# A change to a kernel

A Trainium2 kernel in raw Bass. Each change is traced through the code before it is run; then its result is given, and at the end why.

## The inputs

From the reference program:

~~~python
kernel_name = 'mk_recurrent_d2_jaxref_r8_93f330'
~~~

The reference program's inputs, by name, type and shape:

~~~text
L0_attn_x: float32 [32, 256, 128]
L0_attn_ln1_g: float32 [2, 128]
L0_attn_ln1_b: float32 [2, 128]
L0_attn_ln2_g: float32 [2, 128]
L0_attn_ln2_b: float32 [2, 128]
L0_attn_wq: float32 [2, 128, 128]
L0_attn_bq: float32 [2, 128]
L0_attn_wk: float32 [2, 128, 128]
L0_attn_bk: float32 [2, 128]
L0_attn_wv: float32 [2, 128, 128]
L0_attn_bv: float32 [2, 128]
L0_attn_wo: float32 [2, 128, 128]
L0_attn_w1: float32 [2, 128, 512]
L0_attn_b1: float32 [2, 512]
L0_attn_w2: float32 [2, 512, 128]
L0_ffn_router_w: float32 [64, 128]
L0_ffn_w_gate: float32 [64, 128, 96]
L0_ffn_w_up: float32 [64, 128, 96]
L0_ffn_w_down: float32 [64, 96, 128]
L0_ffn_ws_gate_up: float32 [128, 192]
L0_ffn_ws_down: float32 [96, 128]
L1_attn_Wq: float32 [128, 128]
L1_attn_bq: float32 [128]
L1_attn_Wk: float32 [2, 128, 128]
L1_attn_bk: float32 [2, 128]
L1_attn_Wv: float32 [2, 128, 128]
L1_attn_bv: float32 [2, 128]
L1_attn_Wo: float32 [128, 128]
L1_attn_bo: float32 [128]
L1_attn_ln_g: float32 [128]
L1_attn_ln_b: float32 [128]
L1_ffn_gate_w: float32 [128, 32]
L1_ffn_shared_gate_w: float32 [128, 256]
L1_ffn_shared_up_w: float32 [128, 256]
L1_ffn_shared_down_w: float32 [256, 128]
L1_ffn_routed_gate_w: float32 [32, 128, 256]
L1_ffn_routed_up_w: float32 [32, 128, 256]
L1_ffn_routed_down_w: float32 [32, 256, 128]
~~~

## The kernel

This version passes the check below. Parts that the changes do not touch are left out, as marked.

~~~python
from contextlib import ExitStack
import concourse.bass as bass
from concourse import mybir
F32 = mybir.dt.float32
BF16 = mybir.dt.bfloat16
I32 = mybir.dt.int32
U32 = mybir.dt.uint32
ALU = mybir.AluOpType
ACT = mybir.ActivationFunctionType
X_AXIS = mybir.AxisListType.X
P = 128
C = 128
B = 32
S = 256
TOK = B * S
NT = TOK // P
TPU = S // P
HALF = B // 2
# ... lines 19 to 24 left out
E1, F1 = 32, 256
# ... lines 26 to 28 left out
EPT = E0 // HALF
SORTED_TILES = NT + E1
# ... lines 31 to 37 left out
C_ID, C_BLK, C_TRI, C_IOTA, C_TOKV, C_ONE, C_P = 0, 128, 256, 384, 416, 480, 608
# ... lines 39 to 42 left out
def mixed_layers(nc, x, w0, cols, rows, rot, cst, ws, wsd, we0, wd0, w1, we1, out):
# ... lines 44 to 50 left out
    with ctx:
# ... lines 52 to 57 left out
        ps = ctx.enter_context(nc.psum_tensor("ps", [P, 8, 512], F32))
        X = sb("X", [P, NT, C])
        big = sb("big", [P, E1 * 768])
        words = big[0:E0, 0:TOK // 16]
        WE1 = big[:, :].rearrange("p (e f) -> p e f", e=E1)
        W0 = sb("W0", [P, DEPTH, 1536])
        def early(shape):
            return carve(big[:, :], early_at, shape)
        def late(shape):
            return carve(W0[:, :, :].rearrange("p d n -> p (d n)"), late_at, shape)
        early_at, late_at = [TOK // 16], [0]
        def carve(room, at, shape):
            n = 1
            for d in shape[1:]:
                n *= d
            at[0] += n
            assert at[0] <= room.shape[1]
            ap = room[0:shape[0], at[0] - n:at[0]]
            if len(shape) == 3:
                return ap.rearrange("p (a b) -> p a b", a=shape[1])
            if len(shape) == 4:
                return ap.rearrange("p (a b c) -> p a b c", a=shape[1], b=shape[2])
            return ap
# ... lines 81 to 84 left out
        CST = sb("CST", [P, NCST])
        TRI = sb("TRI", [P, P], BF16)
        ONES = sb("ONES", [P, P], BF16)
# ... lines 88 to 96 left out
        FR = HALF + HALF
# ... lines 98 to 114 left out
        pb = [ps[:, n, :] for n in range(8)]
# ... lines 116 to 121 left out
        att = sb("att", [P, 2, TPU, C])
# ... lines 123 to 127 left out
        ident = CST[:, C_ID:C_ID + P]
        def col(l, c):
            return COL[:, l * NCOL + c:l * NCOL + c + 1]
        def tiles(i, g):
            return bass.ds(TPU * i + HT * g, TPU)
        def x_tile(i, g, t):
            return X[:, TPU * i + HT * g + t, :]
        def z_transposes(pe, out, src, g):
            for t in range(TPU):
                last = pe.transpose(out[:, t * P:(t + 1) * P], src[:, g, t, :], ident)
# ... lines 138 to 146 left out
        z2 = att
# ... lines 148 to 177 left out
        EP = EPT // 2
# ... lines 179 to 186 left out
        N_W = P // 16
        N_Z = SORTED_TILES // HALF
        PICK = 9
        KEYS = PICK + 5
        def layers():
# ... lines 192 to 205 left out
            with nc.Block() as block:
                @block.sync
                def _(sp):
# ... lines 209 to 232 left out
                    def zeros(n):
                        if n:
                            sp.wait_ge(zeroed, 16 * n)
                        sp.dma_start(srt_t[:, bass.ds(N_Z * n, N_Z), :],
                                     zero[:, :].unsqueeze(1).to_broadcast([P, N_Z, ROWW])).then_inc(zeroed, 16)
                    def gates(i):
                        sp.dma_start(wg[:, :, :], we0[bass.ds(EPT * i, EPT), :, :].rearrange("e p f -> p e f"))\
                          .then_inc(wg_in, 16)
                    def downs(i):
                        sp.dma_start(wdn[:, :, :], wd0[bass.ds(EPT * i, EPT), :, :].rearrange("e p f -> p e f"))\
# ... lines 243 to 276 left out
                def _(pool):
# ... lines 278 to 337 left out
                    def gathers(i):
# ... lines 339 to 346 left out
                        for j in range(EP):
                            at = EP * i + j
                            pool.indirect_dma_start(out=xe[i % 2][:, j, :], out_offset=None, in_=xw[:, :],
                                                    in_offset=bass.IndirectOffsetOnAxis(ap=gidx[:, at:at + 1], axis=0),
                                                    bounds_check=TOK - 1).then_inc(rows_in[j], 16)
                    def scatter(i, n):
                        half = slice(n % 2 * CAP, (n % 2 + 1) * CAP)
                        at = EPT * i + n
# ... lines 355 to 360 left out
                        pool.indirect_dma_start(out=ffn0[:, :],
                                                out_offset=bass.IndirectOffsetOnAxis(ap=sidx[:, at:at + 1], axis=0),
# ... lines 363 to 392 left out
                    for n in range(HALF):
# ... lines 394 to 400 left out
                        if n == PICK:
                            pool.wait_ge(ld_late, 48)
                            for m in range(NP // C):
                                pool.tensor_tensor(W1[:, m * C:(m + 1) * C], W1[:, m * C:(m + 1) * C], ident, ALU.add)
# ... lines 405 to 415 left out
                def _(pe):
                    def turn1(f, k):
                        pe.wait_ge(s["z1"], f + 1)
                        for t in range(2 * TPU):
                            last = pe.transpose(pb[6 + k][:, t * P:(t + 1) * P], z1[k][:, t, :], ident)
# ... lines 421 to 427 left out
                    def token_words(n):
                        pe.wait_ge(s["key"], n + 1)
                        pairs = len(routed(n))
                        for k in range(pairs):
                            for g in range(2):
                                for t in range(TPU):
                                    at = ((g * pairs + k) * TPU + t) * N_W
                                    last = pe.matmul(pb[7][0:E0, at:at + N_W], kk[:, k, TPU * g + t, :], SUM[:, :],
# ... lines 436 to 442 left out
                    def expert_rows(i):
                        for j in range(EP):
                            pe.wait_ge(rows_in[j], 16 * (i + 1))
                            last = pe.transpose(pb[6][:, j * P:(j + 1) * P], xe[i % 2][:, j, 0:C], ident)
# ... lines 447 to 456 left out
                    def expert_turn(i):
                        pe.wait_ge(s["eh"], i + 1)
                        for j in range(EP):
                            last = pe.transpose(pb[7][0:F0, j * P:(j + 1) * P], he[:, j, :], ident)
# ... lines 461 to 476 left out
                    def shared_turn(n):
                        pe.wait_ge(s["hs"], 2 * n + 2)
                        for t in range(2 * TPU):
                            last = pe.transpose(pb[7][0:F0, t * P:(t + 1) * P], hs[:, t, :], ident)
# ... lines 481 to 499 left out
                    def turn2(p, g):
                        pe.wait_ge(s["z2"], 2 * p + g + 1)
                        for t in range(TPU):
                            last = pe.transpose(pb[6][:, g * S + t * P:g * S + (t + 1) * P], z2[:, g, t, :], ident)
# ... lines 504 to 533 left out
                    def prob_turn(n, g, heads=(0, 1)):
                        for h in heads:
                            pe.wait_ge(s["probs"], HEADS * (2 * n + g) + h + 1)
                            for t in range(TPU):
                                for k in range(TPU):
                                    last = pe.transpose(pb[2 * g + h][:, k * S + t * P:k * S + (t + 1) * P],
                                                        pr[:, g, h, t, k * P:(k + 1) * P], ident)
# ... lines 541 to 550 left out
                    def project(n, g):
                        pe.wait_ge(s["attT"], 2 * n + g + 1)
                        for t in range(TPU):
                            for h in range(HEADS):
                                d = slice(h * DH, (h + 1) * DH)
                                last = pe.matmul(pb[2 * g + h][:, (1 - h) * S + t * C:(1 - h) * S + (t + 1) * C],
                                                 attT[d, g, t * P:(t + 1) * P], attention_weights(n)[3][d, :],
                                                 start=True, stop=True)
                        last.then_inc(s["wo"], 1)
                    def step(n):
# ... lines 561 to 606 left out
                        project(n, 0)
                        project(n, 1)
# ... lines 609 to 625 left out
                        if n == KEYS:
                            pe.wait_ge(s["firsts"], 1)
                            for h in range(2):
                                last = pe.matmul(pb[6][h * CAP:(h + 1) * CAP, 0:E0], lst[:, :], ident[0:E0, 0:E0],
                                                 start=True, stop=True)
                            last.then_inc(s["turned"], 1)
                    def step_late(n):
                        att, p, i = n < FR, n - 1, n - HALF
                        if att:
# ... lines 635 to 642 left out
                        if att:
# ... lines 644 to 650 left out
                        if att:
# ... lines 652 to 656 left out
                        if att:
# ... lines 658 to 665 left out
                        if att:
                            prob_turn(n, 0, [0])
                        hidden_out(p, 1, [0])
                        if att:
# ... lines 670 to 674 left out
                        if att:
# ... lines 676 to 678 left out
                            project(n, 0)
                        hidden_out(p, 1, [1])
                        if att and not last:
# ... lines 682 to 685 left out
                            project(n, 1)
                            expert_down(i)
                        if last:
                            project(n, 1)
# ... lines 690 to 703 left out
                def _(act):
                    def front(f, k):
                        act.wait_ge(s["zT1"], f + 1)
                        act.activation(ring[:, f % RING, :], pb[6 + k], ACT.Identity, bias=one[:, 0:1]).then_inc(s["xl1"], 1)
# ... lines 708 to 762 left out
                    def expert_out(i):
# ... lines 764 to 766 left out
                        for n in range(EPT):
                            half = slice(n % 2 * CAP, (n % 2 + 1) * CAP)
                            at = EPT * i + C + n
                            last = act.activation(ye[i % 2][half, n // 2, :], pb[7][half, n // 2 * C:(n // 2 + 1) * C],
                                                  ACT.Identity, scale=xe[i % 2][half, n // 2, at:at + 1])
# ... lines 772 to 781 left out
                    def affine2(p, g):
                        act.wait_ge(s["zT2"], 2 * p + g + 1)
                        act.activation(zT2[:, g, :], pb[6][:, g * S:(g + 1) * S], ACT.Identity, bias=col(p // HALF, B2),
# ... lines 785 to 820 left out
                    def step_late(n):
                        att, p, i = n < FR, n - 1, n - HALF
# ... lines 823 to 827 left out
                        if att:
# ... lines 829 to 837 left out
                        elif att:
# ... lines 839 to 860 left out
                def _(dve):
# ... lines 862 to 926 left out
                    def shared_products(n, g):
                        dve.wait_ge(s["sg"], 2 * n + g + 1)
                        for t in range(TPU):
                            at = TPU * g + t
                            last = dve.scalar_tensor_tensor(hs[:, at, :], pb[6 + g][:, t * 2 * F0 + F0:(t + 1) * 2 * F0],
                                                            root[:, n, at:at + 1], hs[:, at, :], ALU.mult, ALU.mult)
# ... lines 933 to 985 left out
                    def search(n, k):
                        at = 4 * (n - PICK) + k
                        if at == 0:
                            word_values()
                        elif 1 <= at <= 8:
                            first_words(at - 1, at)
                        elif at == 9:
                            cut(4, True)
                        elif at == 10:
                            joined(3.0, 16)
                        elif 11 <= at <= 14:
                            first_parts(2 * (at - 11), 2 * (at - 11) + 2)
                        elif at == 15:
                            cut(1, False)
                        elif at == 16:
                            joined(4.0, 1)
                        elif 17 <= at <= 20:
                            first_parts(2 * (at - 17), 2 * (at - 17) + 2)
                        elif at == 21:
# ... lines 1005 to 1072 left out
                    def result(p, g):
                        if g == 0 and p < HALF:
                            dve.wait_ge(xn_out[p % 2], xn_sent(p))
                        dve.wait_ge(s["y"], 2 * p + g + 1)
                        dve.tensor_tensor(X[:, tiles(p % HALF, g), :], by_tile(pb[4 + g][:, 0:S]), R[:, g, :, :],
                                          ALU.add).then_inc(s["xout"], 1)
# ... lines 1079 to 1088 left out
                    def step(n):
# ... lines 1090 to 1110 left out
                        if ffn:
                            result(p, 0)
                        turned(n, 1, [1])
                        attended(n, 0)
                        if ffn:
                            result(p, 1)
# ... lines 1117 to 1139 left out
                    def step_late(n):
                        att, p, i = n < FR, n - 1, n - HALF
                        if att:
# ... lines 1143 to 1152 left out
                        result(p, 0)
                        if att:
# ... lines 1155 to 1159 left out
                        result(p, 1)
                        if att:
# ... lines 1162 to 1178 left out
                    dve.tensor_scalar(W0[:, 0, 1024:1536], W0[:, 0, 1024:1536], 1.0 / GELU, None, ALU.mult)
                    dve.wait_ge(ld_w, 48)
                    dve.tensor_copy(SUM[:, :], CST[:, C_SUM:C_SUM + P // 16])
                    dve.tensor_copy(TRI[:, :], CST[:, C_TRI:C_TRI + P])
                    dve.tensor_copy(ONES[:, :], CST[:, C_ONE:C_ONE + P])
                    dve.wait_ge(s["z1"], 1)
                    stats(0, rows_of)
                    for n in range(HALF):
                        step(n)
                    rows_ahead(HALF)
                    z1_ahead(HALF)
                    for n in range(HALF, FR + 1):
                        step_late(n)
        layers()
        TE = sb("TE", [1, SORTED_TILES // IN_FLIGHT + 1, 2 * IN_FLIGHT], I32)
        PT = 2 * TPU
        W_WO, W_GATE, W_SG, W_SU, W_SD = 640, 768, 800, 1056, 1312
        we1_in, table_ready = sem("mx_we1"), sem("mx_table_ready")
        def stage3(block):
# ... lines 1198 to 1204 stand in the diff
            rb = [late([P, 2, TPU * ROWW]).rearrange("p g (t c) -> p g t c", t=TPU),
                  sb("rb", [P, 2, TPU * ROWW])[:, :, :].rearrange("p g (t c) -> p g t c", t=TPU)]
            n2, rn = late([P, 2, NG]), late([P, 2, NG])
            st, mv = (late([P, 2, TPU * n]).rearrange("p g (t n) -> p g t n", t=TPU) for n in (6, 2))
            ve, nm, rs, nr = (late([P, 2, TPU]) for _ in range(4))
            stA, mvA = late([P, PT, 6]), late([P, PT, 2])
            veA, nmA, rsA, nrA, th, sc, sl, eid = (late([P, PT]) for _ in range(8))
            tef = late([P, 1])
            ca = [late([P, E1]) for _ in range(2)]
            end = [late([P, E1]) for _ in range(2)]
            end_of, new, dg, base, pages = (late([P, E1]) for _ in range(5))
            need = sb("mx_need", [P, E1])
            cnt = sb("mx_cnt", [P, HALF])
            ci = [sb(f"mx_ci{m}", [P, E1], I32) for m in range(2)]
            lr = [WS[:, n * PT * E1:(n + 1) * PT * E1].rearrange("p (t e) -> p t e", t=PT) for n in range(2)]
            far = late([P, PT, E1])
            m8 = sb("mx_m8", [P, PT, 8])
            i8 = sb("mx_i8", [P, PT, 8], U32)
            oh = sb("mx_oh", [P, 2, PT, E1], BF16)
            ix = [sb(f"ix{m}", [P, PT], I32) for m in range(2)]
            carrier = sb("carrier1", [P, 4])
            qkp = [sb(f"qkp{g}", [P, TPU, 3 * C]) for g in range(2)]
            sqb = [pr[:, g, :, :, :].rearrange("p a b c -> p (a b c)")[:, 0:TPU * 3 * C] for g in range(2)]
            vv = [pT[:, g, :, :, :].rearrange("p a b c -> p (a b c)")[:, 0:TPU * 2 * C]
# ... lines 1229 to 1237 stand in the diff
            st0 = [qk[:, g, 1, C:2 * C] for g in range(2)]
            z2 = v
            ls, lb = (COL[:, DEPTH * NCOL + n:DEPTH * NCOL + n + 1] for n in range(2))
            b_qk = ROW[:, 0:3 * C]
            b_parts = sb("mx_b_parts", [P, 3 * C], BF16)
            b_left = pr[:, 0, 0, :, :].rearrange("p a b -> p (a b)")[:, 0:3 * C]
            b_part = pr[:, 0, 1, :, :].rearrange("p a b -> p (a b)")[:, 0:3 * C // 2].bitcast(BF16)
            b_v0, b_v1, b_o = (ROW[:, n * C:(n + 1) * C].unsqueeze(1).to_broadcast([P, TPU, C])
                               for n in (3, 4, 5))
            pb = [ps[:, n, :] for n in range(8)]
            half, other = slice(0, S), slice(S, 2 * S)
            logit_bank = pb[7][:, S:S + PT * E1].rearrange("p (t e) -> p t e", t=PT)
            rank_bank = pb[6][:, S:S + PT * E1].rearrange("p (t e) -> p t e", t=PT)
            count_bank = pb[6][:, S + PT * E1:S + PT * E1 + E1]
            x1_flat = X[:, :, :].rearrange("p t c -> p (t c)")
            def pair_tiles(i):
                return bass.ds(PT * i, PT)
            class Step:
                def __init__(self, i, m, r):
# ... lines 1257 to 1259 left out
                    self.turn = not known or -1 <= i <= HALF - 2
                    self.begin = not known or 0 <= i < HALF
                    self.cont = not known or 1 <= i <= HALF
                    self.end = not known or i >= 2
# ... lines 1264 to 1268 left out
                for i in range(-2, 4):
                    step(Step(i, i % 2, i // 2))
                for i in range(4, HALF + 2):
                    step(Step(i, i % 2, i // 2))
            @block.sync
            def _(sp):
                def load(j, m):
                    sp.dma_start(xi[m], x_t[:, pair_tiles(j), :]).then_inc(ld[m], 16)
                    sp.dma_start(gv[m], ffn0_t[:, pair_tiles(j), :]).then_inc(ld[m], 16)
                def rows(k):
                    m = k.m
                    if k.placed_ahead(0):
                        for g in range(2):
                            sp.wait_ge(placed[m][g], 16 * TPU * k.ahead[0])
                    sp.dma_start(rb[m][:, :, :, R_X1:R_S1].rearrange("p g t c -> p (g t) c"),
                                 X[:, pair_tiles(k.i), :]).then_inc(row_in[m], 16)
                def step(k):
                    i = k.i
                    if k.rows:
                        sp.wait_ge(s["x1"], i + 3)
# ... lines 1289 to 1294 stand in the diff
                for j in range(2):
                    load(j, j)
                steps(sp, step)
                sp.wait_ge(we1_in, 16 * HALF)
                for m in range(2):
                    sp.wait_ge(row_in[m], 8 * HALF)
                    for g in range(2):
                        sp.wait_ge(placed[m][g], 8 * TPU * HALF)
            @block.gpsimd
            def _(pool):
                pool.memset(carrier[:, :], 0.0)
                for m in range(2):
                    pool.memset(rb[m][:, :, :, R_KEY:R_X1], 0.0)
                pool.drain()
                def power(a, b, c, d, mean_var, part, n, done):
                    pool.tensor_tensor(a, mean_var[:, :, 1], EPS4[:, 0:a.shape[1]], ALU.add)
                    pool.tensor_scalar(b, mean_var[:, :, 0], -1.0, None, ALU.mult).then_inc(part, 1)
                    pool.wait_ge(part, 2 * n + 1)
                    pool.tensor_tensor(c, a, MHALF4[:, 0:a.shape[1]], ALU.pow).then_inc(part, 1)
                    pool.wait_ge(part, 2 * n + 2)
                    pool.tensor_tensor(d, b, c, ALU.mult).then_inc(done, 1)
                def rstd(p, g):
                    pool.wait_ge(s["stats"], 2 * p + g + 1)
                    power(ve[:, g, :], nm[:, g, :], rs[:, g, :], nr[:, g, :], mv[:, g, :, :], s["pw"], 2 * p + g, s["rstd"])
                def rstd_rows(j):
                    pool.wait_ge(s["statsA"], j + 1)
                    if not isinstance(j, int) or j:
                        pool.wait_ge(s["zA"], j)
                    power(veA, nmA, rsA, nrA, mvA, s["pwA"], j, s["rstdA"])
                def residual(j, m):
                    pool.wait_ge(s["gsil"], j + 1)
                    pool.wait_ge(s["top"], j - 1)
                    pool.tensor_tensor(gv[m], gv[m], X[:, pair_tiles(j), :], ALU.mult).then_inc(s["xm"], 1)
                    pool.wait_ge(s["xm"], j + 1)
                    pool.tensor_tensor(carrier[:, 0:1], carrier[:, 2:3], carrier[:, 3:4], ALU.add)
                    pool.tensor_tensor(X[:, pair_tiles(j), :], gv[m], xi[m], ALU.add).then_inc(s["x1"], 1)
                def key(k):
# ... lines 1332 to 1335 left out
                    pool.tensor_copy(rb[m][:, :, :, R_KEY].rearrange("p g t -> p (g t)"),
                                     CST[:, bass.ds(C_TOKV + PT * (k.i - 1), PT)])
                def place(k, g):
# ... lines 1339 to 1341 left out
                    pool.wait_ge(s["xs"], p + 1)
# ... lines 1343 to 1345 left out
                    for t in range(TPU):
                        pool.indirect_dma_start(out=srt[:, :],
                                                out_offset=bass.IndirectOffsetOnAxis(
                                                    ap=ix[m][:, TPU * g + t:TPU * g + t + 1], axis=0),
                                                in_=rb[m][:, g, t, :], in_offset=None,
                                                bounds_check=SORTED_TILES * P - 1).then_inc(placed[m][g], 16)
                def step(k):
                    if k.end:
# ... lines 1354 to 1356 left out
                    if k.cont:
                        key(k)
                    if k.end:
                        place(k, 1)
                    if k.cont:
                        rstd(k.i - 1, 0)
                    if k.cont:
# ... lines 1364 to 1368 left out
            def _(pe):
                def project(i, m, g, b):
                    if isinstance(i, int) and i == 0:
                        pe.wait_ge(s["biases"], 1)
                    pe.wait_ge(s["xT"], 2 * i + g + 1)
                    for t in range(TPU):
                        xt = xT[m][:, g, t * P:(t + 1) * P]
                        pe.matmul(pb[2 * g + t], xt, W1[:, 0:4 * C], start=True, stop=False)
                        pe.matmul(pb[2 * g + t][:, 0:3 * C], ONES[:, :], b_parts[:, :], start=False, stop=True)
                        last = pe.matmul(pb[b][:, t * C:(t + 1) * C], xt, W1[:, 4 * C:5 * C], start=True, stop=True)
                    last.then_inc(s["proj"], 1)
                def hidden(p, m, g):
                    pe.wait_ge(s["qkb"], 2 * p + g + 1)
                    for n in range(2 * TPU):
                        last = pe.matmul(pb[2 * g + n // 2][:, n % 2 * S:(n % 2 + 1) * S],
                                         W1[:, W_SG + n * P:W_SG + (n + 1) * P], xT[m][:, g, :], start=True, stop=True)
                    last.then_inc(s["gu"], 1)
                def states(p, g):
                    pe.wait_ge(s["kn"], 2 * p + g + 1)
                    pe.wait_ge(s["z2"], 2 + 2 * (p - 1) + g + 1)
                    for k in range(2):
                        for t in range(TPU):
                            last = pe.matmul(pb[4 + g][:, k * C:(k + 1) * C], qkp[g][:, t, (k + 1) * C:(k + 2) * C],
                                             vv[g][:, t, k * C:(k + 1) * C], start=(t == 0), stop=(t == TPU - 1))
                    last.then_inc(s["states"], 1)
                def queries(p, g, b):
                    for t in range(TPU):
                        last = pe.transpose(pb[b][:, t * P:(t + 1) * P], qkp[g][:, t, 0:C], ident)
                    last.then_inc(s["qTp"], 1)
# ... lines 1398 to 1404 stand in the diff
                    for g in range(2):
                        for t in range(TPU):
                            last = pe.matmul(logit_bank[:, TPU * g + t, :], xT[m][:, g, t * P:(t + 1) * P],
                                             W1[:, W_GATE:W_GATE + E1], start=True, stop=True)
                    last.then_inc(s["logits"], 1)
                def ranks(i, m):
                    pe.wait_ge(s["oh"], i + 1)
                    for t in range(PT):
                        pe.matmul(rank_bank[:, t, :], TRI[:, :], oh[:, m, t, :], start=True, stop=(t == 0))
# ... lines 1414 to 1420 stand in the diff
                    for t in range(TPU):
                        last = pe.matmul(pb[4 + g][:, S + t * C:S + (t + 1) * C], qT[:, g, t * P:(t + 1) * P],
                                         stt_[g], start=True, stop=True)
                    last.then_inc(s["lin"], 1)
                def shared(p, g, b):
                    pe.wait_ge(s["hmul"], 2 * p + g + 1)
                    for t in range(TPU):
                        for n in range(2):
                            last = pe.matmul(pb[b][:, t * C:(t + 1) * C], hid[g][:, n * S + t * P:n * S + (t + 1) * P],
                                             W1[:, W_SD + n * C:W_SD + (n + 1) * C], start=(n == 0), stop=(n == 1))
                    last.then_inc(s["down"], 1)
                def turn(p, g, b):
                    pe.wait_ge(s["z2"], 2 + 2 * p + g + 1)
                    z_transposes(pe, pb[b], z2, g).then_inc(s["zTp"], 1)
                def out(p, g, b):
                    for t in range(TPU):
                        last = pe.matmul(pb[b][:, t * C:(t + 1) * C], zT[:, g, t * P:(t + 1) * P],
                                         W1[:, W_WO:W_WO + C], start=True, stop=True)
                    last.then_inc(s["wo"], 1)
                def step(k):
                    i, m, p = k.i, k.m, k.i - 1
                    if k.cont:
                        if k.end:
                            pe.wait_ge(s["sh"], 2 * p)
                        shared(p, 0, 6)
                    if k.end:
                        pe.wait_ge(s["s1"], 2 * p + 1)
                        turn(p - 1, 1, 7)
                    if k.begin:
                        if k.cont:
                            pe.wait_ge(s["sh"], 2 * p + 1)
                        project(i, m, 0, 6)
                    if k.end:
                        pe.wait_ge(s["zT"], 2 * p)
                        out(p - 1, 1, 7)
                    if k.cont:
                        states(p, 0)
                        pe.wait_ge(s["s1"], 2 * p + 2)
                    if k.begin:
                        pe.wait_ge(s["lg"], i + 1)
                    if k.cont:
                        queries(p, 0, 7)
                    if k.turn:
                        rows(i + 1, 1 - m, 0, 7)
                    if k.cont:
                        states(p, 1)
                        pe.wait_ge(s["qT"], 2 * p + 1)
                    if k.turn:
                        pe.wait_ge(s["xT"], 2 * (i + 1) + 1)
                    if k.cont:
                        queries(p, 1, 7)
                    if k.turn:
                        rows(i + 1, 1 - m, 1, 7)
                    if k.cont:
                        attention(p, 0)
                    if k.begin:
                        if k.cont:
# ... lines 1478 to 1485 stand in the diff
                        hidden(i, m, 0)
                    if k.turn:
                        pe.wait_ge(s["xT"], 2 * (i + 1) + 2)
                    if k.cont:
                        turn(p, 0, 7)
                        if k.begin:
                            pe.wait_ge(s["v1"], 2 * i + 2)
                        else:
                            pe.wait_ge(s["sh"], 2 * p + 1)
                        shared(p, 1, 6)
                    if k.begin:
                        hidden(i, m, 1)
                    if k.cont:
                        pe.wait_ge(s["zT"], 2 * p + 1)
                    if k.turn:
                        logits(i + 1, 1 - m)
                    if k.cont:
                        out(p, 0, 7)
                    if k.end and not k.cont:
                        pe.wait_ge(s["tef"], 1)
                        pe.matmul(pb[0][0:1, 0:P], tef[:, :], ident, start=True, stop=True).then_inc(s["table"], 1)
                steps(pe, step)
            @block.scalar
            def _(act):
# ... lines 1510 to 1522 left out
                def queries(k, g, b):
                    if k.turn:
# ... lines 1525 to 1531 left out
                    if k.placed_ahead(lag):
                        act.wait_ge(placed[m][g], 16 * TPU * k.ahead[lag])
                def shared(k, g, b):
                    m = 1 - k.m
                    row_room(k, -1, m, g)
                    act.wait_ge(s["down"], 2 * (k.i - 1) + g + 1)
                    act.activation(rb[m][:, g, :, R_SH:ROWW], by_tile(pb[b][:, half]), ACT.Copy).then_inc(s["sh"], 1)
                def norm(p, g):
                    act.wait_ge(s["rstd"], 2 * p + g + 1)
                    for t in range(TPU):
                        last = act.activation(z2[:, g, t, :], pb[4 + g][:, S + t * C:S + (t + 1) * C], ACT.Identity,
                                              bias=nr[:, g, t:t + 1], scale=rs[:, g, t:t + 1])
                    last.then_inc(s["z2"], 1)
                def affine(p, g, b):
                    act.wait_ge(s["zTp"], 2 * p + g + 1)
                    act.activation(zT[:, g, :], pb[b][:, half], ACT.Identity, bias=lb, scale=ls).then_inc(s["zT"], 1)
                def gate_rows(k, lag):
                    m = k.m
                    act.wait_ge(ld[m], 32 * (k.ahead[lag] + 1))
                    act.activation(gv[m], gv[m], ACT.Silu).then_inc(s["gsil"], 1)
# ... lines 1552 to 1558 stand in the diff
                    act.wait_ge(s["top"], i + 1)
                    act.activation(th, m8[:, :, 0], ACT.Tanh, scale=0.5)
                def weight():
                    act.activation(sc, th, ACT.Identity, bias=PHALF[:, 0:1], scale=0.5)
                def scaled(k):
                    m = 1 - k.m
# ... lines 1565 to 1571 stand in the diff
                    i, m, p = k.i, k.m, k.i - 1
                    if k.end:
                        norm(p - 1, 1)
                    if k.cont:
# ... lines 1576 to 1581 stand in the diff
                        gate_rows(k, 2)
# ... lines 1583 to 1589 stand in the diff
                    if k.turn:
                        turned(i + 1, 1 - m, 0, 7)
                    if k.begin:
                        score(i)
                        rooted(i, 0)
                        squared(0)
                        weight()
                    if k.cont:
                        queries(k, 1, 7)
                    if k.turn:
                        turned(i + 1, 1 - m, 1, 7)
                    if k.cont:
                        norm(p, 0)
                    if k.begin:
                        rooted(i, 1)
                        squared(1)
                    if k.cont:
                        affine(p, 0, 7)
                        shared(k, 1, 6)
                    if k.begin:
# ... lines 1610 to 1614 left out
            def _(dve):
                ones = CST[:, C_ONE:C_ONE + E1]
                def of_all(row):
                    return row.unsqueeze(1).to_broadcast([P, PT, E1])
                def values(i, g, b):
                    dve.tensor_tensor(vv[g][:, :, C:2 * C], by_tile(pb[b][:, half]), b_v1, ALU.add).then_inc(s["v1"], 1)
# ... lines 1621 to 1649 left out
                def result(k, g, b):
                    m, p = k.m, k.i - 2
                    if k.placed_ahead(-2):
                        dve.wait_ge(placed[m][g], 16 * TPU * k.ahead[-2])
                    dve.wait_ge(s["wo"], 2 * p + g + 1)
                    dve.tensor_tensor(rb[m][:, g, :, R_S1:R_SH], by_tile(pb[b][:, half]), b_o, ALU.add)\
                       .then_inc(s["s1"], 1)
                def residual(j, m):
                    dve.wait_ge(s["gsil"], j + 1)
                    dve.tensor_tensor(gv[m], gv[m], X[:, pair_tiles(j), :], ALU.mult).then_inc(s["xm"], 1)
# ... lines 1660 to 1662 left out
                def stats_rows(j):
# ... lines 1664 to 1666 left out
                    for t in range(PT):
                        dve.bn_stats(stA[:, t, :], x1_flat[:, bass.ds(C * (PT * j + t), C)])
                def moments_rows(j):
                    for t in range(PT):
                        last = dve.bn_aggr(mvA[:, t, :], stA[:, t, :])
                    last.then_inc(s["statsA"], 1)
                def scores(k):
                    i = k.i
                    if k.end:
                        dve.wait_ge(s["wo"], 2 * (i - 2) + 1)
                    dve.wait_ge(s["logits"], i + 1)
                    dve.tensor_copy(lr[k.m], logit_bank).then_inc(s["lg"], 1)
                def best(i, m):
                    for t in range(PT):
                        last = dve.max(out=m8[:, t, :], in_=lr[m][:, t, :])
                    last.then_inc(s["top"], 1)
                def which(m):
                    for t in range(PT):
                        dve.max_index(out=i8[:, t, :], in_max=m8[:, t, :], in_values=lr[m][:, t, :])
                def number():
                    dve.tensor_copy(eid, i8[:, :, 0])
# ... lines 1688 to 1694 stand in the diff
                    dve.tensor_scalar(ci[m][:, :], ca[m], float(P - 1), None, ALU.add)
                def pages_of(m):
                    dve.tensor_scalar(ci[m][:, :], ci[m][:, :], P.bit_length() - 1, None, ALU.logical_shift_right)
                def needed(m):
                    dve.tensor_tensor(need[:, :], ci[m][:, :], ci[1 - m][:, :], ALU.subtract)
                    dve.tensor_tensor(end_of[:, :], ci[1 - m][:, :], pages[:, :], ALU.add)
                def given(m):
                    dve.tensor_tensor_scan(end[m], need[:, :], ones, end[1 - m][:, E1 - 1:E1], ALU.add, ALU.mult)
                    dve.tensor_tensor(new[:, :], ci[m][:, :], pages[:, :], ALU.add)
                    dve.scalar_tensor_tensor(far[:, :, :], of_all(end_of[:, :]), float(P), lr[m], ALU.mult, ALU.is_le)
                def fresh(p, m):
                    dve.tensor_tensor(new[:, :], end[m], new[:, :], ALU.subtract)
                    dve.scalar_tensor_tensor(dg[:, :], end[m], CST[:, C_P:C_P + 1], ones,
                                             ALU.is_le, ALU.mult, accum_out=cnt[:, bass.ds(p, 1)])
                def moved():
                    dve.scalar_tensor_tensor(dg[:, :], need[:, :], 0.0, new[:, :], ALU.is_gt, ALU.mult)
                def pushed():
                    dve.scalar_tensor_tensor(far[:, :, :], of_all(dg[:, :]), float(P), far[:, :, :], ALU.mult, ALU.mult)
                    dve.tensor_tensor(pages[:, :], pages[:, :], dg[:, :], ALU.add)
# ... lines 1714 to 1716 left out
                def picked(m):
                    dve.tensor_tensor(far[:, :, :], lr[m], oh[:, m, :, :], ALU.mult)
# ... lines 1719 to 1726 left out
                def table_rows():
# ... lines 1728 to 1735 left out
                    dve.tensor_scalar(TE[:, :, :], TE[:, :, :], E1 - 1, None, ALU.bitwise_and)\
                       .then_inc(table_ready, 1)
                def step(k):
                    i, m, p = k.i, k.m, k.i - 1
                    q = 1 - m
                    if k.cont:
                        dve.wait_ge(s["nrm"], p + 1)
                        dve.tensor_scalar(n2[:, :, :], n2[:, :, :], 1e-6, None, ALU.add)
                        pages_up(q)
                    if k.begin:
                        scores(k)
                    if k.end:
                        result(k, 0, 7)
                    dve.drain()
                    if k.cont:
                        inverse(0)
                        inverse(1)
                        pages_of(q)
                    if k.end:
                        slots(k)
                    dve.drain()
                    if k.cont:
                        normed(0)
                        needed(q)
                        normed(1)
# ... lines 1761 to 1771 stand in the diff
                        fresh(p, q)
                    dve.drain()
                    if k.cont:
                        state(p, 0)
                    if k.begin:
                        which(m)
                    dve.drain()
                    if k.begin:
                        number()
                        dve.wait_ge(s["proj"], 2 * i + 1)
                        bias(i, 0)
                        values(i, 0, 6)
                    if k.cont:
                        moved()
                        state_keys(p, 1)
                    dve.drain()
                    if k.begin:
                        hot(m)
                    if k.cont:
                        state(p, 1)
                        pushed()
                        stats(p, 0)
                        dve.drain()
                        moments(p, 0)
                        added(q)
                    if k.begin:
                        squares(i, 0)
                    dve.drain()
# ... lines 1800 to 1806 stand in the diff
                        dve.drain()
                        moments(p, 1)
                        picked(q)
                    if k.rows and not k.begin:
                        residual(i + 2, m)
                    if k.rows:
                        stats_rows(i + 2)
                    if k.begin:
                        squares(i, 1)
                        gated(i, 0)
                    if k.rows or k.cont:
                        dve.drain()
                    if k.cont:
                        summed()
                    if k.rows:
                        moments_rows(i + 2)
                    if k.cont and not k.begin:
                        dve.tensor_reduce(tef[:, :], cnt[:, :], X_AXIS, ALU.add).then_inc(s["tef"], 1)
                    if k.end and not k.cont:
                        table_rows()
                def biases():
# ... lines 1828 to 1836 left out
                    last.then_inc(s["biases"], 1)
                for b in (ca[1], end[1], base[:, :], pages[:, :], ci[1][:, :]):
# ... lines 1839 to 1841 left out
                biases()
                steps(dve, step)
        carrier_a = sb("carrier_a", [P, 2])
        def stage4(block):
# ... lines 1846 to 1850 left out
            at = [0]
            xt = [carve(room, at, [P, n_t, C]) for _ in range(2)]
            tail = [carve(room, at, [P, n_t, ROWW - C]) for _ in range(2)]
            un = [carve(room, at, [P, n_t, C]) for _ in range(2)]
            ob = [carve(room, at, [P, n_t, C]) for _ in range(2)]
            xT = [zT[:, k // 2, k % 2 * P:(k % 2 + 1) * P] for k in range(n_t)]
            hb = [pr[:, k // 2, k % 2, :, :].rearrange("p a b -> p (a b)")[:, 0:F1] for k in range(n_t)]
            wu = [b.rearrange("p g t c -> p (g t c)") for b in (z, v, att)] + [ROT[:, :]]
# ... lines 1859 to 1864 left out
            def part(b, at):
                return tail[b][:, :, at - C:at]
            @block.sync
            def _(sp):
                def load(j, b):
                    sp.dma_start(xt[b], srt_t[:, bass.ds(n_t * j, n_t), 0:C]).then_inc(row_in[b], 16)
                def load_tail(j, b):
                    sp.dma_start(tail[b], srt_t[:, bass.ds(n_t * j, n_t), C:ROWW]).then_inc(end_in[b], 16)
# ... lines 1873 to 1892 left out
            def _(pe):
# ... lines 1894 to 1902 left out
                def row_transpose(k, b, pairs):
                    if k == 0:
                        pe.wait_ge(row_in[b], 16 * pairs)
                    pe.transpose(xTp(k), xt[b][:, k, :], ident).then_inc(s["xTp"], 1)
# ... lines 1907 to 1915 left out
                def experts(j):
                    e = nc.values_load_multi_w_load_instructions(
                        TE[0:1, bass.ds(j, 1), :], engines=[mybir.EngineType.PE], min_val=0, max_val=E1 - 1,
                        skip_runtime_bounds_check_because="the table holds a count of experts, clamped to E1 - 1")[1]
# ... lines 1920 to 1944 left out
            def _(act):
                def experts(j):
                    e = nc.values_load_multi_w_load_instructions(
                        TE[0:1, bass.ds(j, 1), :], engines=[mybir.EngineType.Activation], min_val=0, max_val=E1 - 1,
                        skip_runtime_bounds_check_because="the table holds a count of experts, clamped to E1 - 1")[1]
# ... lines 1950 to 1952 left out
                def result(j, b):
                    act.wait_ge(s["sum"], j + 1)
                    act.activation(un[b], un[b], ACT.Silu).then_inc(s["silu2"], 1)
                def chunk(c, b, last=False):
                    if not last:
                        e = experts(c + 1)[1]
                    for k in range(n_t):
# ... lines 1960 to 1963 left out
                        if k == 2 and (not isinstance(c, int) or c):
                            result(c - 1, 1 - b)
# ... lines 1966 to 1977 left out
                result(chunks - 1, 1)
# ... lines 1979 to 2030 left out
            def _(pool):
                def store(j, b):
# ... lines 2033 to 2035 left out
                    for k in range(n_t):
                        pool.indirect_dma_start(out=out[:, :],
                                                out_offset=bass.IndirectOffsetOnAxis(ap=io[b][:, k:k + 1], axis=0),
# ... lines 2039 to 2050 left out
def pack(inputs):
# ... lines 2052 to 2086 left out
    k[:, C_IOTA:C_IOTA + E1] = np.arange(E1)
# ... lines 2088 to 2101 left out
    e = np.concatenate([a["L1_ffn_routed_gate_w"], a["L1_ffn_routed_up_w"],
                        a["L1_ffn_routed_down_w"].reshape(E1, 2, P, C).transpose(0, 2, 1, 3).reshape(E1, P, 2 * C)],
                       axis=2)
    d["we1"] = e.transpose(1, 0, 2).reshape(P, E1 * 768)
# ... lines 2106 to 2119 left out
~~~

## The check

Each version is built for the chip and then run in the instruction-level simulator with its race detector on. The run must end, and the outputs must be finite and agree with the reference within bounds. A version can fail by a data race, a semaphore race, a deadlock, NaN or inf, wrong values, a read of memory that it has not written, or a refusal by the build. The simulator fills memory that was never written with NaN and refuses most reads of bytes that still belong to an earlier tile.

## Change 1, to the kernel above

~~~diff
--- before.py
+++ after.py
@@ -1198,7 +1198,7 @@
             s = sems("mx", ["proj", "qkb", "vb", "v1", "sq", "n2", "nrm", "kn", "gu", "sgate", "hmul", "down",
                             "sh", "states", "state", "qTp", "qT", "lin", "stats", "rstd", "z2", "zTp", "zT", "wo", "s1",
                             "tef", "table", "idx", "gsil", "x1", "statsA", "rstdA", "zA", "xTp", "xT", "logits", "lg",
-                            "top", "oh", "xs", "xm", "pw", "pwA", "biases"])
+                            "top", "oh", "xs", "xm", "pw", "pwA", "biases", "ranked"])
             ld = [sem(f"mx_ld{m}") for m in range(2)]
             row_in = [sem(f"mx_row_in{m}") for m in range(2)]
             placed = [[sem(f"mx_placed{m}{g}") for g in range(2)] for m in range(2)]
@@ -1229,9 +1229,10 @@
                   .rearrange("p (t c) -> p t c", t=TPU) for g in range(2)]
             hid = [pT[:, g, :, :, :].rearrange("p a b c -> p (a b c)")[:, 512:1024] for g in range(2)]
             xT = [attT, ROT[:, :].rearrange("p (g s) -> p g s", g=2)]
-            zA = [b.rearrange("p g t c -> p (g t) c") for b in (z, att)]
             n_w = E1 * 768 // HALF
-            at = [E1 * 768 - 4 * PT * C]
+            at = [E1 * 768 - 5 * PT * C]
+            zA = [z[:, :, :, :].rearrange("p g t c -> p (g t) c"), carve(big[:, :], at, [P, PT, C]),
+                  att[:, :, :, :].rearrange("p g t c -> p (g t) c")]
             xi, gv = ([carve(big[:, :], at, [P, PT, C]) for _ in range(2)] for _ in range(2))
             qT = qk[:, :, 0, :]
             stt_ = [qk[:, g, 1, 0:C] for g in range(2)]
@@ -1289,6 +1290,8 @@
                         if not k.known or i + 4 < HALF:
                             load(i + 4, k.m)
                     if k.begin:
+                        if i == HALF - 2:
+                            sp.wait_ge(s["xs"], i)
                         sp.dma_start(big[:, bass.ds(n_w * i, n_w)], we1[:, bass.ds(n_w * i, n_w)])\
                           .then_inc(we1_in, 16)
                         rows(k)
@@ -1398,7 +1401,7 @@
                 def rows(j, m, g, b):
                     pe.wait_ge(s["zA"], j + 1)
                     for t in range(TPU):
-                        last = pe.transpose(pb[b][:, S + t * P:S + (t + 1) * P], zA[m][:, TPU * g + t, :], ident)
+                        last = pe.transpose(pb[b][:, S + t * P:S + (t + 1) * P], zA[j % 3][:, TPU * g + t, :], ident)
                     last.then_inc(s["xTp"], 1)
                 def logits(j, m):
                     pe.wait_ge(s["xT"], 2 * j + 2)
@@ -1414,7 +1417,8 @@
                         for n in range(t):
                             pe.matmul(rank_bank[:, t, :], ONES[:, :], oh[:, m, n, :], start=False, stop=(n == t - 1))
                     for t in range(PT):
-                        pe.matmul(count_bank, ONES[:, :], oh[:, m, t, :], start=(t == 0), stop=(t == PT - 1))
+                        last = pe.matmul(count_bank, ONES[:, :], oh[:, m, t, :], start=(t == 0), stop=(t == PT - 1))
+                    last.then_inc(s["ranked"], 1)
                 def attention(p, g):
                     pe.wait_ge(s["qT"], 2 * p + g + 1)
                     pe.wait_ge(s["state"], 2 * p + g + 1)
@@ -1478,8 +1482,8 @@
                             pe.wait_ge(s["hmul"], 2 * p + 2)
                         else:
                             pe.wait_ge(s["v1"], 1)
+                        project(i, m, 1, 6)
                         ranks(i, m)
-                        project(i, m, 1, 6)
                     if k.cont:
                         attention(p, 1)
                     if k.begin:
@@ -1552,7 +1556,7 @@
                 def norm_rows(j, m):
                     act.wait_ge(s["rstdA"], j + 1)
                     for t in range(PT):
-                        last = act.activation(zA[m][:, t, :], x1_flat[:, bass.ds(C * (PT * j + t), C)], ACT.Identity,
+                        last = act.activation(zA[j % 3][:, t, :], x1_flat[:, bass.ds(C * (PT * j + t), C)], ACT.Identity,
                                               bias=nrA[:, t:t + 1], scale=rsA[:, t:t + 1])
                     last.then_inc(s["zA"], 1)
                 def score(i):
@@ -1565,7 +1569,7 @@
                     for g in range(2):
                         row_room(k, -1, m, g)
                     for t in range(PT):
-                        last = act.activation(rb[m][:, t // TPU, t % TPU, 0:C], zA[m][:, t, :], ACT.Identity,
+                        last = act.activation(rb[m][:, t // TPU, t % TPU, 0:C], zA[(k.i - 1) % 3][:, t, :], ACT.Identity,
                                               scale=sc[:, t:t + 1])
                     last.then_inc(s["xs"], 1)
                 def step(k):
@@ -1576,6 +1580,8 @@
                         shared(k, 0, 6)
                     if k.end:
                         affine(p - 1, 1, 7)
+                    if k.turn and k.cont:
+                        norm_rows(i + 1, 1 - m)
                     if k.cont:
                         gate(p, 1)
                     if k.rows:
@@ -1583,7 +1589,7 @@
                     if k.cont:
                         scaled(k)
                     act.drain()
-                    if k.turn:
+                    if k.turn and not k.cont:
                         norm_rows(i + 1, 1 - m)
                     if k.cont:
                         queries(k, 0, 7)
@@ -1688,7 +1694,8 @@
                 def hot(m):
                     dve.tensor_tensor(oh[:, m, :, :], eid.unsqueeze(2).to_broadcast([P, PT, E1]),
                                       of_all(CST[:, C_IOTA:C_IOTA + E1]), ALU.is_equal).then_inc(s["oh"], 1)
-                def ranked(m):
+                def ranked(i, m):
+                    dve.wait_ge(s["ranked"], i + 1)
                     dve.tensor_tensor(lr[m], rank_bank, of_all(base[:, :]), ALU.add)
                     dve.tensor_tensor(ca[m], count_bank, ca[1 - m], ALU.add)
                 def pages_up(m):
@@ -1761,11 +1768,11 @@
                     dve.drain()
                     if k.cont:
                         given(q)
+                    if k.end:
+                        result(k, 1, 7)
                     if k.begin:
                         best(i, m)
                     dve.drain()
-                    if k.end:
-                        result(k, 1, 7)
                     if k.cont:
                         gated(p, 1)
                         state_keys(p, 0)
@@ -1800,7 +1807,7 @@
                     if k.begin:
                         dve.wait_ge(s["proj"], 2 * i + 2)
                         bias(i, 1)
-                        ranked(m)
+                        ranked(i, m)
                         values(i, 1, 6)
                     if k.cont:
                         stats(p, 1)
~~~

### Trace

1. The diff, in order.
- (a) Semaphore `ranked` joins the `mx` list.
- (b) `zA` becomes three buffers: `z`, a carve of `big`, `att`. The carve base drops by `PT*C`.
- (c) sync waits `xs >= i` at `i == HALF - 2`, before the `we1` load.
- (d) PE `rows` reads `zA[j % 3]`.
- (e) The last count matmul of `ranks` increments `ranked`.
- (f) PE issues `project(i, m, 1, 6)` before `ranks(i, m)`; bank 6 and banks 2, 3.
- (g) `norm_rows` and `scaled` index `zA` modulo 3.
- (h) For `turn and cont`, ACT runs `norm_rows(i + 1)` earlier, before `gate` and `scaled`.
- (i) DVE `ranked(i, m)` waits `ranked >= i + 1`.
- (j) DVE `result(k, 1, 7)` moves ahead of `best`.

2. Carve (b). `PT = 4`, `C = 128`, so one buffer is 512 columns and `big` has 32 × 768 = 24576. The base is 22016: `zA[1]` is 22016–22528, `xi` 22528–23552, `gv` 23552–24576. The end equals the width, so the assert holds, and `xi` and `gv` keep their old places. `z` and `att` are sliced with four dims and rearranged to 512 columns.

3. Does a weight load overwrite `zA[1]`? `n_w` is 1536; chunk 13 ends at 21504, and chunk 14 covers 21504–23040, hence `zA[1]`. Its users are j = 1, 4, 7, 10, 13. The last `scaled` read, `(k.i - 1) % 3` with j = 13, is in step 14 and brings `xs` to 14. The added wait is `xs >= 14`. PE's transposes of j = 13 finished earlier: `turned` in ACT's step 12 consumes them. Closed.

4. Can that wait hang? `scaled` in step 14 writes `rb[1]` for row 13, whose room comes from row 11, placed at step 13. It needs neither `rows` of 14 nor chunk 14. The residual inputs are already consumed, since the sync wait `x1 >= i + 3` at i = 13 means 16. No cycle in the printed lines.

5. Moved `norm_rows` (g, h). At step i it writes `zA[(i+1) % 3]`. At i = 5 that is index 0, last holding j = 3, which `scaled` read in step 4, earlier on ACT. `scaled` of step 5 reads index 1, and j = 5 sits in index 2. Its `first_words` analogue does not exist here; the only input wait is `rstdA >= i + 2`, filled from statistics that DVE makes at step i - 1 through `moments_rows(i + 2)`. The new first reader, PE `rows`, waits `zA >= j + 1`. Three buffers suffice.

6. `result(k, 1, 7)` (j). It waits `wo >= 2(i-2) + 2`, from PE's `out(p - 1, 1, 7)`. Before that, PE waits `s1 >= 2p + 1`, from `result(k, 0, 7)`, which is still earlier on DVE. `project(i, m, 0, 6)` needs `xT` and `sh`, not `best`. The move does not cycle.

7. Semaphore (e, i). One increment per `ranks`; after trip i the value is i + 1, matching DVE's wait. The increment rides on the matmul, and matmuls complete in order, so all ranks and counts are done. After `ranks`, PE touches bank 6 again only in `shared(p, 1, 6)`, behind `v1 >= 2*i + 2`, which follows `ranked` on DVE. That is closed on the consumer side.

8. The swap (f). What order did `ranks` give to the `project` behind it? `ranks` begins with `pe.wait_ge(s["oh"], i + 1)`. `oh` comes from `hot(m)`, which on DVE stands after
`values(i, 0, 6)`, the read of `pb[6][:, 0:256]`. So in the old order `project(i, m, 1, 6)` overwrote `pb[6][:, 0:256]` only after that read. In the new order that wait comes after the write.

9. Is there another wait? For i = 0 the `else` branch has `pe.wait_ge(s["v1"], 1)`, so `values(0, 0, 6)` is done. For i = 1, p = 0, the branch is `pe.wait_ge(s["hmul"], 2)`, which is `gated(0, 1)`. DVE's order in step 1: `gated(p, 1)`, `state_keys(p, 0)`, `fresh`, drain, `state(p, 0)`, `which`, drain, `number`, wait `proj >= 3`, `bias(1, 0)`, `values(1, 0, 6)`. So `hmul` = 2 arrives before the read.

10. The earlier PE waits of step 1 after `project(1, m, 0, 6)`: `s1 >= 2p + 2` (`result`, absent or early), `lg >= 2` (`scores`, at the head of DVE's step), `kn`, `z2`, `qT >= 1`, `xT >= 5`, and in `attention(0, 0)` `state >= 1`. By name `state` is posted by `state(p, 0)`, again before `values`. `xT >= 5` is the g = 0 half, which ACT posts ahead of `score` and `rooted`. The `project` itself waits `xT >= 4`, old by then. The producer of `kn` is in left-out lines; `normed(0)` and `normed(1)` fit its name and stand before `values`, while `state_keys(p, 1)`, after it, would close the gap. This cannot be settled from the print.

11. Timing at i = 1. Once `state` is 1, PE has two attention matmuls, two x-matmuls and bias matmuls, then the `pb[6]` write. DVE meanwhile has four `max_index`, a drain, `number`, the two-tile `bias`, then `values`. PE reaches bank 6 with nothing holding it. The Trainium skill's PSUM page says TensorE writing a bank and quadrant while VectorE reads it is a collision that hardware does not arbitrate. Here even the same columns are involved: a late read takes the g = 1 values. A middle trip, i = 7, has the same shape with `hmul >= 14`, and so does i = 15.

12. Other effects of (f). `project` writes banks 2 and 3 after `hmul`, before which `gate(p, 1)` and `gated(p, 1)` read them. `start=True` in `project` clears bank 6's bits, but now before `ranks`, and each rank group opens with its own `start=True`. No accumulation is cut.

13. Weighing. The buffers, the chunk-14 wait and the `ranked` handshake hold. The swap removes the `oh` wait from ahead of the bank-6 write, and from trip i = 1 nothing printed orders `project(i, m, 1, 6)` after `values(i, 0, 6)`. An unordered PSUM write and read is expected to be met by the race detector before wrong values are compared. The remaining doubt is the unseen producer of `kn`.

Verdict before the run: it fails with a data race (chance of passing: 20 in 100).

### Result

The version failed with a data race.

~~~text
PsumBankConflict: PSUM bank conflict (core 0): PE WRITE(ps) and the earlier DVE READ(ps) both use PSUM bank 6, partitions 0-31, and nothing orders them: the earlier instruction is DVE instruction #1914 and engine PE is only synchronized with DVE instructions through #1907.
Prior Instruction I-13836 : DVE TensorTensor out=[dt.float32@pT_set+128:[[2048, 128], [256, 2], [1, 128]]] in=[dt.float32@ps_set+3072:[[4096, 128], [1, 256]], dt.float32@ROW_set+512:[[768, 128], [0, 2], [1, 128]]] op=AluOpType.add  update:S[mx_v1]++1
Current Instruction I-11190 :  PE Matmult out=[dt.float32@ps_set+3072:[[4096, 128], [1, 128]]] in=[dt.float32@W1_set+512:[[1568, 128], [1, 128]], dt.float32@ROT_set+256:[[512, 128], [1, 128]]] start_tensor_calc=True stop_tensor_calc=True tile_size=(128, 128) tile_position=(0, 0) 
~~~

## Trying a fix

Step 8 found this. Prior `ps_set+3072` with `ROW_set+512` is `values(i, 0, 6)` reading bank 6; current `ROT_set+256` is `project(i, 1, 1, 6)`, odd i. PE knows DVE only through #1907, the read is #1914. A wait on `v1` restores what `oh` gave and keeps the new order.

~~~diff
--- before.py
+++ after.py
@@ -1481,6 +1481,5 @@
                         if k.cont:
                             pe.wait_ge(s["hmul"], 2 * p + 2)
-                        else:
-                            pe.wait_ge(s["v1"], 1)
+                        pe.wait_ge(s["v1"], 2 * i + 1)
                         project(i, m, 1, 6)
                         ranks(i, m)
~~~

After `values(i, 0, 6)` the count of `v1` is 2i + 1, so the write follows the read on every trip. That read needs only `proj >= 2 * i + 1`, already posted, and DVE work that the old `oh` wait also covered, so no cycle is expected. The next increment waits for `proj >= 2 * i + 2`, behind this wait. The remaining risk is a hidden fault in the moved `norm_rows`, the third buffer or the chunk-14 wait, partly in left-out lines. Chance of passing: 86 in 100.

The patched version passed the check.

The run confirms that the `v1` wait orders the bank 6 write behind `values(i, 0, 6)`; the patched version was not run on a chip. It cures the fault and keeps the swap. The matmuls of `project(i, m, 1, 6)` into `pb[2]` that precede the first bank 6 write wait too, though the fault does not need that. The third buffer, moved `norm_rows` and chunk-14 wait passed only together, so none is proven alone.

## Why change 1 failed

The rule, from the message and the Trainium skill's PSUM page: a TensorE write and a VectorE read of one bank and quadrant need ordering. Before the change, the `oh` wait at the head of `ranks(i, m)` stood ahead of `project(i, m, 1, 6)` and supplied it.

On a chip the fault is real too: the page says that hardware does not arbitrate, raises an error and can return wrong data. How often the two would overlap there was not measured.

The trace in hindsight. The forecast of a data race was right. Steps 8 and 9 decided it: the lost `oh` wait, then `hmul` shown to come before the read.

Step 11 is false in "two x-matmuls and bias matmuls, then the `pb[6]` write". `project` writes bank 6 inside the t loop, so one x-matmul and one bias matmul precede the first write. Step 7 is false at i = 0 in "only in `shared(p, 1, 6)`". With no `cont` there, the next bank 6 write is `shared(0, 0, 6)` in step 1, behind `hmul >= 1`.

Step 10 left the producer of `kn` open and took that of `state` from its name; the message settles that neither covers the read. Its list of PE's waits also omits `zA >= 3`, at the head of `rows(2, 0, g, 7)`; ACT posts it in `norm_rows`, and by the same message it does not cover the read either. Step 12's claim about what `gated` reads rests on left-out lines, and so does step 9's taking `gated(0, 1)` as what posts `hmul`.

The patched version passed, so the check found no second fault behind the first.

To carry over. When matmul calls on one queue are swapped, list the waits at the head of the call that moved back, and check whether one of them also ordered another engine's earlier read or write of a PSUM bank that the other call writes.
